# A change to a kernel

A Trainium2 kernel in raw Bass. Each change is traced through the code before it is run; then its result is given, and at the end why.

## The kernel

This version passes the check below. Parts that the changes do not touch are left out, as marked.

~~~python
from contextlib import ExitStack
from dataclasses import dataclass
import numpy as np
import concourse.bass as bass
from concourse import mybir
ALU = mybir.AluOpType
ACT = mybir.ActivationFunctionType
AX = mybir.AxisListType
F32 = mybir.dt.float32
F32R = mybir.dt.float32r
F16 = mybir.dt.float16
I32 = mybir.dt.int32
U32 = mybir.dt.uint32
P = 128
N = 1250
D = 1024
HW = 512
KT = D // P
NT = -(-N // P)
LAST = N - (NT - 1) * P
# ... lines 21 to 47 left out
KVW = FA * FA + 1
I_FF = 352
# ... lines 50 to 52 left out
START = 1
# ... lines 54 to 59 left out
NH = H_UP
NSTEP = NT * NH
class Chain:
    def __init__(self, eng, sem, base=0):
        self.eng, self.sem, self.base, self.n = eng, sem, base, 0
    def step(self, ins):
        ins.then_inc(self.sem, 1)
        self.n += 1
        self.eng.wait_ge(self.sem, self.base + self.n)
def need(eng, sem, count):
    if not (isinstance(count, int) and count <= 0):
        eng.wait_ge(sem, count)
# ... lines 72 to 75 left out
KEYS_FROM = 20
# ... lines 77 to 99 left out
def gather_items():
    items, counts = [], [0, 0]
    for g in range(NG):
        each = OVER[g] + PLANES[g]
        for t in range(NT):
            over_at = [each * c // OVER[g] for c in range(OVER[g])]
            for at in range(each):
                over = at in over_at
                part = over_at.index(at) if over else at - sum(a < at for a in over_at)
# ... lines 109 to 124 left out
def gps_layer(nc, x, src, dst, edge_type_8, weight, root, bias, w_gate, b_gate, gamma, w_q, w_kv,
              w_out, ff_gate, ff_up, ff_down, out):
    with ExitStack() as ctx:
        def sem(name):
            return ctx.enter_context(nc.semaphore(name))
        def keep(name, shape, dt):
            return ctx.enter_context(nc.sbuf_tensor(name, shape, dt))
        def stage_tensors(*specs):
            with ExitStack() as st:
                return [st.enter_context(nc.sbuf_tensor(*spec)) for spec in specs]
# ... lines 135 to 148 left out
        before = keep("before", [P, P], F32)
# ... lines 150 to 161 left out
        shift = keep("shift", [P, NT], F32)
# ... lines 163 to 165 left out
        stats2 = keep("stats2", [P, 2 * NT, 6], F32)
# ... lines 167 to 170 left out
        rstd_1 = keep("rstd_1", [P, NT], F32)
# ... lines 172 to 181 left out
        unfit = keep("unfit", [P, 1], F32)
# ... lines 183 to 194 left out
        _, ZBIAS = stage_tensors(("below_z_bias", [P, 4 * P], F32), ("z_bias", [P, D], F32))
# ... lines 196 to 198 left out
        U = keep("U", [P, NT, D], F32)
# ... lines 200 to 208 left out
        TH = keep("TH", [P, 2, KT, P], F32R)
        TL = keep("TL", [P, 2, KT, P], F32R)
        WG_H, WG_L, WD_H, T2H, T2L, HF, HP, HSC, _, NAT, _, WD_L, YO, _, XF = stage_tensors(
# ... lines 212 to 219 left out
        WH = keep("WH", [P, 2, KT, HW], F32R)
# ... lines 221 to 226 left out
        US0, US1, XD, ZD, MD, US2, ROUND_KEYS, ROUND_AT = stage_tensors(
# ... lines 228 to 230 left out
        US = (US0, US1, US2)
# ... lines 232 to 235 left out
        ps = ctx.enter_context(nc.psum_tensor("ps", [P, 8, 512], F32))
# ... lines 237 to 240 left out
        KVS = [KVS_[:, 0], KVS_[:, 1], KVS_[:, 2], KV_LAST[:]]
        QT = KVM[:].rearrange("p b e -> p (b e)")[:, 0:4 * P].rearrange("p (g n) -> p g n", g=4)
# ... lines 243 to 295 left out
        f_ready = [sem(f"f_ready{half}") for half in range(2)]
# ... lines 297 to 338 left out
        rest_ready = sem("rest_ready")
        prod_d = sem("prod_d")
        gate_copied = sem("gate_copied")
        dve_d = sem("dve_d")
        x2_ready = sem("x2_ready")
        mv2_ready = sem("mv2_ready")
# ... lines 345 to 347 left out
        wt_hi = sem("wt_hi")
        wt_lo = sem("wt_lo")
# ... lines 350 to 357 left out
        th_e = sem("th_e")
        tl_e = sem("tl_e")
        gu_ps = sem("gu_ps")
# ... lines 361 to 363 left out
        th2 = sem("th2")
        tl2 = sem("tl2")
        down_ps = sem("down_ps")
        y_ready = sem("y_ready")
        y_out = [sem(f"y_out{s}") for s in range(2)]
# ... lines 369 to 371 left out
        WO = flat_a[:, 0:D]
        TMPQ = flat_b[:, 0:2 * DH * FA].rearrange("p (h j e) -> p h j e", h=2, e=FA)
        KVL = flat_b[:, 2 * FA * FA:2 * FA * FA + 2 * KVW].rearrange("p (b e) -> p b e", b=2)
# ... lines 375 to 381 left out
        def key_features(eng, s, half, ready):
            h = slice(4 * half, 4 * half + 4)
            vt = VT[:, h, :]
            key = QK[:, s, HID:2 * HID].rearrange("p (h j) -> p h j", h=HEADS)[:, h, :]
            eng.tensor_tensor(F[half][:, :, 1:FA, :], key.unsqueeze(3).broadcast_to([P, 4, DH, FA]),
                              vt.unsqueeze(2).broadcast_to([P, 4, DH, FA]), ALU.mult)
            eng.tensor_copy(F[half][:, :, 0, :], vt).then_inc(ready, 1)
# ... lines 389 to 404 left out
        def ev_home(n):
# ... lines 406 to 408 left out
            if h < H_ROOT:
                r, b = (h - H_REL) // 2, (h - H_REL) % 2
                g = max(g for g in range(NG) if r >= GROUPS[g][0])
                return y_d[g][bass.ds(NP * (r - GROUPS[g][0]) + t * P, P), HW * b:HW * b + HW]
# ... lines 413 to 415 left out
        def raw_rows(h, k):
            b = slice(HW * ((h - 1) % 2), HW * ((h - 1) % 2) + HW)
            r = slice(k * P, (k + 1) * P)
# ... lines 419 to 424 left out
            return w_gate[r, b]
        def stored_sum(eng, rd, i):
            eng.wait_ge(acc_out[i % 2], 16 * (NBK // 2) * rd + 16 * (i // 2 + 1 + NT // 2))
        def agg_bank(i):
            return 2 * (i % 2)
# ... lines 430 to 445 stand in the diff
        def down_blocks(n):
            b = wt_bank(n)
            return ps[:, b:b + 2, :].rearrange("p b (k n) -> p (b k) n", n=2 * P)
        def wt_parts(n):
            m, a, h, w = NAT_TILES[n]
            got = two_banks(wt_bank(n))
            if m < 2:
                c = slice(I_FF * m + a, I_FF * m + a + h)
                return [(WG_H[:, :, c], WG_L[:, :, c], got[:, :, 0:h])]
            c = slice(a, a + h)
            got = down_blocks(n)
            return [(WD_H[:, 0:2, c], WD_L[:, 0:2, c], got[:, 0:2, :]),
                    (WD_H[0:96, 2, c], WD_L[0:96, 2, c], got[0:96, 2, :])]
        def fp4_scales(v, ch, x_, sc, sign=1):
# ... lines 460 to 468 left out
        def quantize(v, ch, x_, tmp, sc):
# ... lines 470 to 475 left out
            ch.step(v.tensor_tensor(x_, x_, tmp, ALU.subtract))
            return v.tensor_tensor(xb, xb, sc[:, 0].unsqueeze(2).broadcast_to(w), ALU.mult)
        QSTEPS = 8
        def more_rounds(eng, body, first=None):
            eng.wait_ge(rounds_ready, 1)
            n = eng.value_load(rounds[:], min_val=1, max_val=ROUNDS_MAX + 1)
            with eng.If(n > 1):
                if first is not None:
                    first()
                with eng.Fori(1, n) as rd:
                    body(rd)
# ... lines 487 to 502 left out
        def _(sp):
            sp.sem_inc(y_out[0], START)
            sp.sem_inc(y_out[1], START)
# ... lines 506 to 508 left out
            def load_x(t):
                n = P if t < NT - 1 else LAST
# ... lines 511 to 574 left out
            def store_sum(rd, i):
                sp.wait_ge(acc_done, NBK * rd + i + 1 + START)
# ... lines 577 to 586 left out
            def load_gate_rows(t):
# ... lines 588 to 590 left out
                sp.dma_start(ZD[:, t % 2, :], z_d[rows(t), :]).then_inc(tile_in[t % 2], 16)
            def load_mix_rows(t):
                sp.wait_ge(mix_out[t % 2], 16 * (t // 2 + 1))
                sp.dma_start(MD[:, t % 2, :], mix_d[rows(t), :]).then_inc(tile_in[t % 2], 16)
            for n in range(NSTEP + 1):
# ... lines 596 to 618 left out
                if n == NSTEP - 6:
                    sp.wait_ge(prod, NSTEP - NT + 2)
                    load_u(1, 0)
                    load_u(1, 1)
                if n == NSTEP - 4:
                    sp.wait_ge(prod, NSTEP - NT + 4)
                    load_rows(0)
                    load_rows(1)
                if n == NSTEP - 2:
                    sp.wait_ge(prod, NSTEP - NT + 6)
                    load_gate_rows(0)
                    load_gate_rows(1)
                if n == NSTEP:
                    sp.wait_ge(prod, NSTEP - NT + 8)
                    load_mix_rows(0)
                    load_mix_rows(1)
            sp.wait_ge(prod, NSTEP - NT + 9)
# ... lines 636 to 662 left out
            for t in range(2, NT):
                if t < NT - 1:
                    load_u(n_rounds, t + 1)
                sp.wait_ge(x2_ready, t - 1)
# ... lines 667 to 679 left out
            sp.wait_ge(wq_out, 48 * R)
            for n in range(4):
                load_nat(n)
            for n in range(4, len(NAT_TILES)):
                sp.wait_ge(wt_ps, n - 3)
# ... lines 685 to 695 stand in the diff
            ch = Chain(pool, pool_c)
            g.memset(ident[:], 0.0)
            g.memset(before[:], 1.0)
            g.memset(head_mask[:], 1.0)
            ch.step(g.memset(valid[:], 1.0))
# ... lines 701 to 704 left out
            lch = Chain(pool, pool_ln)
            def row_scales(n):
                a, b = LN_TILES[n]
                tiles, many = slice(a, b), slice(0, b - a)
# ... lines 709 to 711 left out
                lch.step(g.tensor_tensor(shift[:, tiles], mv1[:, tiles, 0], rstd[:, tiles], ALU.mult))
                g.tensor_scalar(shift[:, tiles], shift[:, tiles], -1.0, None, ALU.mult).then_inc(ln_rstd, 1)
# ... lines 714 to 718 left out
            def low_rows(q):
# ... lines 720 to 722 left out
                g.tensor_tensor(WL[:, h % 2, k, 0:w], RAW[:, q % 4, 0:w],
                                WH[:, h % 2, k, 0:w].bitcast(F32), ALU.subtract).then_inc(w_lo, 1)
# ... lines 725 to 777 left out
            def gather(m):
# ... lines 779 to 786 left out
                fetch_rows(m.index % RING, m.column, m.group).then_inc(xg_in[m.index % RING], 16)
# ... lines 788 to 846 left out
            def rest(t):
# ... lines 848 to 850 left out
                g.tensor_tensor(MD[:, s, :], MD[:, s, :], XN[s], ALU.add).then_inc(rest_ready, 1)
            def second_rstd(n, tiles):
                pool.wait_ge(mv2_ready, n)
# ... lines 854 to 860 left out
            second_rstd(1, slice(0, 4))
# ... lines 862 to 878 left out
            rest(NT - 1)
            second_rstd(2, slice(4, NT - 2))
            rescaled(1)
            scaled(2)
            for t in range(2, NT):
# ... lines 884 to 890 stand in the diff
            dve.sem_inc(tl2, START)
            dve.sem_inc(y_ready, START)
            dve.sem_inc(acc_done, START)
            dve.sem_inc(oh_lo, FIRST)
            dve.sem_inc(oh_dve, EC)
            dve.sem_inc(dve_list, 16)
            v = nc.vector
            lnch = Chain(dve, dve_ln)
            def row_stats(t):
                s = t % 5
                dve.wait_ge(x_in[x_slot(t)], 16 * (t // 6 + 1))
                v.bn_stats(stats[:, s, 0, :], xs(t)[:, 0:512])
                lnch.step(v.bn_stats(stats[:, s, 1, :], xs(t)[:, 512:D]))
                v.bn_aggr(mv1[:, t, :], stats[:, s].rearrange("p a b -> p (a b)")).then_inc(ln_stats, 1)
            def first_low(q):
                dve.wait_ge(w_hi, q + 1)
                v.scalar_tensor_tensor(WL[:, 0, q, 0:3 * HID], raw(q), gam[:, q:q + 1],
                                       WH[:, 0, q, 0:3 * HID].bitcast(F32), ALU.mult,
                                       ALU.subtract).then_inc(w_lo, 1)
            def row_norms(n):
                tiles = slice(*LN_TILES[n])
                dve.wait_ge(ln_rstd, 2 * n + 2)
                v.reciprocal(qkv_scale[:, tiles], norms[:, tiles])
            def lo_x(t):
                if t in [a for a, b in LN_TILES]:
                    row_norms([a for a, b in LN_TILES].index(t))
                dve.wait_ge(xth_ready, t + 1)
                v.tensor_tensor(XTL[:, t], two_banks(2 * (t % 2)), XTH[:, t].bitcast(F32),
                                ALU.subtract).then_inc(xtl_ready, 1)
# ... lines 920 to 957 left out
            edge_chain = Chain(dve, dve_e)
            again_chain = Chain(dve, dve_again)
# ... lines 960 to 1247 left out
            def round_results(rd):
# ... lines 1249 to 1253 left out
                steps = lambda w, a: (sums[:, a + 1:a + w + 1], sums[:, a:a + w])
# ... lines 1255 to 1269 left out
                for j in range(NG):
                    now = slice(CHUNK0[j], CHUNK0[j] + NT * GCB[j])
                    at = v.scalar_tensor_tensor(
# ... lines 1273 to 1299 left out
            def key_parts():
                dve.wait_ge(key_done, NT)
                dve.wait_ge(kvm_ready, 3)
                for b in range(2):
                    part = v.scalar_tensor_tensor(KVL[:, b, :], ps[:, 2 + b, 0:KVW], parity[:, b:b + 1],
                                                  KVM[:, b, :].bitcast(F32), ALU.mult, ALU.subtract)
                part.then_inc(kv_parts, 1)
# ... lines 1307 to 1313 left out
            def query_low(t):
                s = t % 2
                dve.wait_ge(q_hi, t + 1)
                v.scalar_tensor_tensor(QS[:, :, 2, :], QK[:, s, 0:HID].rearrange("p (g i) -> p g i", g=4),
                                       DH ** -0.5, QS[:, :, 0, :], ALU.mult,
                                       ALU.subtract).then_inc(q_lo, 1)
# ... lines 1320 to 1356 left out
            def left_over(m):
# ... lines 1358 to 1361 left out
                v.scalar_tensor_tensor(OLO[:], XG[:, m.index % RING, :].bitcast(F32), weight_list[:, m.column:m.column + 1],
                                       OHI[:].bitcast(F32), ALU.mult, ALU.subtract).then_inc(oh_lo, 1)
            def plane(m):
                acc, base = ACCS[m.sum % 2], ACCS[m.sum % 2]
                dve.wait_ge(xg_in[m.index % RING], 16 * (m.index // RING + 1))
                if m.part > 0:
                    dve.wait_ge(plane_done, m.count)
                elif m.group == 0:
# ... lines 1370 to 1375 left out
                v.scalar_tensor_tensor(acc[:], XG[:, m.index % RING, :].bitcast(F32),
# ... lines 1377 to 1390 left out
            def edge_chunk(rd, q):
# ... lines 1392 to 1395 left out
                v.scalar_tensor_tensor(rows_, rows_.bitcast(F32), weight_list[:, q:q + 1],
                                       OHI[:].bitcast(F32), ALU.mult, ALU.subtract).then_inc(oh_lo, 1)
# ... lines 1398 to 1403 left out
            def evacuate_gate(n):
                h, t, s = n // NT, n % NT, n % 4
                b = h - H_GATE
                dve.wait_ge(prod, n + 1)
                dve.wait_ge(ev, n)
                dve.wait_ge(ev_out[s], 16 * (n // 4))
                v.tensor_tensor(ev_slot(s), ps[:, prod_bank(n), :], ZBIAS[:, HW * b:HW * b + HW],
                                ALU.add).then_inc(ev, 1)
            dve.wait_ge(mix_ps, NT)
            v.tensor_scalar(rstd_1[:], rstd[:], 1.0, None, ALU.add)
            for n in range(min(AGG_FROM[0], QUANT_FROM) - 1, NSTEP):
                if n - 1 == NT * H_GATE:
                    dve.wait_ge(bgate_in, 16)
                if n - 1 >= NT * H_GATE:
                    evacuate_gate(n - 1)
# ... lines 1419 to 1426 left out
                if 0 <= r < R and at in (2, 3, 5):
                    m = (2, 3, 5).index(at)
                    if m == 0:
                        dve.wait_ge(wq_in, 48 * (r + 1))
                    ch = Chain(dve, dve_q, (3 * r + m) * QSTEPS)
# ... lines 1432 to 1437 stand in the diff
                for t in range(NT):
                    dve.wait_ge(base_in[t % 2], 16 * (t // 2 + 1))
                    v.tensor_tensor(ACCS[t % 2][:], ACCS[t % 2][:], BIASB[:], ALU.add).then_inc(base_done, 1)
                edge_words_again()
                edge_ranks()
                count_edges()
            def round_dve(rd):
# ... lines 1445 to 1447 left out
                with dve.Fori(0, EC // 4) as i:
                    for s in range(4):
                        list_column(EC * rd + EC + 4 * i + s, s, bass.ds(4 * i + s, 1))
                round_results(rd)
                for j in range(NG):
                    dve.wait_ge(weights_in[j], 16 * NT * GCB[j] * rd + 16 * NT * OVER[j])
                for q in range(NCH):
                    edge_chunk(rd, q)
                    g, t, c = chunk_tile(q)
                    if c == 0 and q > 0:
# ... lines 1458 to 1490 stand in the diff
                return mv
            def xf_begin(t):
                s = t % 2
                dve.wait_ge(xf_normed, t + 1)
                ch = Chain(dve, dve_x[0], 3 * t)
                ch.step(fp4_scales(v, ch, xf_tile(t), XSC[:, s], -1))
            def xf_round(t):
                xf = xf_tile(t)
                dve.wait_ge(magic_ready, t + 1)
                ch = Chain(dve, dve_x[1], t)
                ch.step(v.scalar_tensor_tensor(xf, XP[:], ROUND_MAGIC, xf, ALU.max, ALU.add))
                v.scalar_tensor_tensor(xf, XP[:], ROUND_MAGIC, xf, ALU.max, ALU.subtract).then_inc(x_rounded, 1)
            def lo_xf(t):
                s = t % 2
                dve.wait_ge(th_e, t + 1)
                v.tensor_tensor(TL[:, s], two_banks(0), TH[:, s].bitcast(F32), ALU.subtract).then_inc(tl_e, 1)
            def hidden(t):
                s = t % 2
                dve.wait_ge(silu_ready, t + 1)
                ch = Chain(dve, dve_h, (QSTEPS + 1) * t)
                ch.step(v.tensor_tensor(HF[:], HF[:], ps[:, 3 + 2 * s, 0:I_FF], ALU.mult))
                quantize(v, ch, HF[:], HP[:], HSC[:, :, 0:I_FF // QB]).then_inc(h_ready, 1)
                dve.wait_ge(h_ready, t + 1)
            def lo_hidden(t):
                s = t % 2
                dve.wait_ge(th2, 2 * t + 2)
                got = ps[:, 2 + 2 * s, 0:3 * P].rearrange("p (c n) -> p c n", n=P)
                v.tensor_tensor(T2L[:, 0:2], got[:, 0:2], T2H[:, 0:2].bitcast(F32), ALU.subtract)
                v.tensor_tensor(T2L[0:96, 2], got[0:96, 2], T2H[0:96, 2].bitcast(F32),
                                ALU.subtract).then_inc(tl2, 1)
            def residual(t):
                s = t % 2
                dve.wait_ge(down_ps, t + 1 + START)
# ... lines 1524 to 1529 stand in the diff
                    for hi, lo, got in wt_parts(n):
                        wt = v.tensor_tensor(lo, got, hi.bitcast(F32), ALU.subtract)
                    wt.then_inc(wt_lo, 1)
# ... lines 1533 to 1539 stand in the diff
                if t == 5:
                    xf_begin(0)
                if t == 6:
# ... lines 1543 to 1580 stand in the diff
                pe.sem_inc(count, START)
            pe.sem_inc(agg_used, FIRST)
            pe.sem_inc(oh_used, EC)
            t_ = nc.tensor
            pe.wait_ge(ident_ready, 1)
            def transpose_x(t):
                pe.wait_ge(xn_ready, t + 1)
                need(pe, xtl_ready, t - 1)
                for k in range(KT):
                    mm = t_.transpose(two_banks(2 * (t % 2))[:, k, :], xs(t)[:, k * P:(k + 1) * P], ident[:])
                mm.then_inc(xt_ps, 1)
            def product(n, beside):
                h, t = n // NT, n % NT
                s, w, bank = h % 2, w_cols(h), prod_bank(n)
                if h == 0:
                    pe.wait_ge(xtl_ready, t + 1)
                need(pe, ev, n - 3)
                for k in range(KT):
                    if t == 0:
                        pe.wait_ge(w_lo, KT * h + k + 1)
                    for j, (a, b) in enumerate(((XTH, WH), (XTH, WL), (XTL, WH))):
                        mm = t_.matmul(ps[:, bank, 0:w], a[:, t, k, :], b[:, s, k, 0:w],
                                       start=(k == 0 and j == 0), stop=(k == KT - 1 and j == 2))
                    if k < KT - 1:
                        beside(n, k)
                mm.then_inc(prod, 1)
                beside(n, KT - 1)
            def edge_offsets():
                pe.wait_ge(tot_ready, 1)
                t_.matmul(ps[0:EP, 0, 0:NBK], before[0:EP, 0:EP], e_tot[0:EP, :], start=True, stop=True)
                t_.matmul(ps[:, 0, NBK:2 * NBK], ones[0:EP, :], e_tot[0:EP, :], start=True,
                          stop=True).then_inc(off_ps, 1)
            def run_ends_t(level):
                pe.wait_ge(run_ready, 2 * level + 1)
                if level == 0:
                    pe.wait_ge(consts, NCONST)
                    t_.matmul(ps[0:EP, 0, 3 * P:3 * P + 1], ones[0:EP, 0:EP], unsorted[0:EP, 0:1], start=True,
                              stop=True)
                t_.transpose(ps[0:NG, 0, 0:EP], run_ends[0:EP, 0:NG], ident[0:EP, 0:EP])
                t_.transpose(ps[0:NG, 0, P:P + EP], run_ends[0:EP, NG:2 * NG],
                             ident[0:EP, 0:EP]).then_inc(run_ps, 1)
            def run_carry_t(level):
                pe.wait_ge(run_ready, 2 * level + 2)
                t_.transpose(ps[0:EP, 0, 2 * P:2 * P + NG], flat_a[0:NG, 2 * P:2 * P + EP],
                             ident[0:NG, 0:NG]).then_inc(run_ps, 1)
            def bucket_totals():
                pe.wait_ge(totals_ready, 1)
                t_.matmul(ps[:, 0, 0:NBK], ones[0:EP, :], e_tot[0:EP, :], start=True, stop=True)
                t_.matmul(ps[:, 0, NBK:NBK + 1], ones[0:EP, :], unfit[0:EP, :], start=True,
                          stop=True).then_inc(totals_ps, 1)
            def open_left():
                pe.wait_ge(consts, NCONST)
                t_.matmul(ps[:, 1, 0:NB], zeros16[:], iota[:, 0:NB], start=True, stop=False, skip_group_check=True)
            def count_left(q):
# ... lines 1635 to 1637 left out
                t_.matmul(ps[:, 1, t:NB:NT], LEFT16[:, q % 8, :], LEFT_REL[:, q, :], start=False, stop=False,
                          skip_group_check=True).then_inc(left_used, 1)
            def close_left():
                t_.matmul(ps[:, 1, 0:NB], zeros16[:], iota[:, 0:NB], start=False, stop=True,
                          skip_group_check=True).then_inc(left_ps, 1)
            def open_lists():
                two = iota[:, 0:SW].unsqueeze(1).broadcast_to([P, 2, SW])
                t_.matmul(ps[:, 0, 0:2 * SW], zeros16[:], two, start=True, stop=False, skip_group_check=True)
            def list_column(c, s):
                pe.wait_ge(oh_dve, c + 1)
                pe.wait_ge(oh_act, c + 1)
                t_.matmul(ps[:, 0, 0:SW], oh_src(s), oh_chunk(s), start=False, stop=False,
# ... lines 1650 to 1660 left out
            def key_heads(t, half):
                s = t % 2
                pe.wait_ge(f_ready[half], t + 1)
# ... lines 1664 to 1672 left out
            def query_t(t):
                pe.wait_ge(q_lo, t + 1)
                need(pe, q_copied, t)
                for g in range(4):
                    mm = t_.transpose(ps[0:96, 0, P * g:P * (g + 1)],
                                      QS[:, g].rearrange("p j i -> p (j i)"), ident[:])
                mm.then_inc(q_ps, 1)
            def query_heads(t, group):
# ... lines 1681 to 1686 left out
                for b in range(2):
                    mm = t_.matmul(ps[:, 2 + b, 0:KVW], QT[0:96, group, :], KVS[group][0:96, b, :],
                                   start=True, stop=True)
                mm.then_inc(g_ps, 1)
            def attention_t(t):
                pe.wait_ge(attn_ready, t + 1)
                t_.transpose(ps[:, 3, 3 * P:4 * P], AT[:], ident[:]).then_inc(attn_ps, 1)
            def mix(t):
                pe.wait_ge(attn_copied, t + 1)
                pe.wait_ge(wo_in, 16)
                for b in range(2):
                    mm = t_.matmul(ps[:, 2 + b, :], ATT[:], WO[:, 512 * b:512 * b + 512], start=True,
                                   stop=True)
                mm.then_inc(mix_ps, 1)
            def sum_rows(low, one_hot, bank, first, last):
                for j, part in enumerate((OHI[:], low)):
                    for b in range(2):
                        mm = t_.matmul(ps[:, bank + b, :], S1H[:, one_hot, :], part[:, 512 * b:512 * b + 512],
                                       start=(first and j == 0), stop=(last and j == 1))
                return mm
            def aggregate(m):
                if m.part == 0:
                    need(pe, acc_done, m.sum - 1 + START)
                pe.wait_ge(oh_lo, FIRST + m.count + 1)
                sum_rows(OLO[:], m.count % 4, agg_bank(m.sum), m.part == 0,
                         m.part == OVER[m.group] - 1).then_inc(agg_used, 1)
            def aggregate_round(rd, q):
                g, t, c = chunk_tile(q)
                i = NT * g + t
                if c == 0:
                    pe.wait_ge(acc_done, NBK * rd + i - 1 + START)
# ... lines 1718 to 1720 left out
            def beside(n, k):
                if 1 <= n < NT - 1 and k == TRANSPOSE_AT[n]:
                    transpose_x(n + 1)
                if (n, k) in RUNS_AT:
                    level, back = divmod(RUNS_AT.index((n, k)), 2)
# ... lines 1726 to 1738 left out
                t, half = divmod(n - KEYS_FROM, 2)
                if 0 <= t < NT and k == 4:
                    key_heads(t, half)
# ... lines 1742 to 1744 left out
                if 0 <= t < NT:
                    if (at, k) == (0, 4):
                        query_t(t)
                    if (at, k) in QUERY_PLACES:
                        query_heads(t, QUERY_PLACES.index((at, k)))
                    if (at, k) == (2, 6):
                        attention_t(t)
                if AGGREGATES_AT[n]:
                    every = KT // len(AGGREGATES_AT[n])
                    if k % every == every - 1 and k // every < len(AGGREGATES_AT[n]):
# ... lines 1755 to 1761 stand in the diff
                pe.wait_ge(words_ready, rd + 2)
                open_lists()
                with pe.Fori(0, EC // 4) as i:
                    for s in range(4):
                        list_column(EC * rd + EC + 4 * i + s, s)
# ... lines 1767 to 1769 left out
            def first_pe():
                pe.wait_ge(acc_done, NBK + START)
                edge_offsets()
                pe.wait_ge(words_ready, 2)
                t_.matmul(ps[:, 1, 0:SB], zeros16[:], iota[:, 0:SB], start=True, stop=False, skip_group_check=True)
                with pe.Fori(0, EC // 4) as i:
                    for s in range(4):
                        pe.wait_ge(oh_dve, EC + 4 * i + s + 1)
                        pe.wait_ge(oh_act, EC + 4 * i + s + 1)
                        t_.matmul(ps[:, 1, 0:SB], oh_dst(s), oh_bk(s), start=False, stop=False,
                                  skip_group_check=True).then_inc(oh_used, 1)
                t_.matmul(ps[:, 1, 0:SB], zeros16[:], iota[:, 0:SB], start=False, stop=True,
                          skip_group_check=True).then_inc(left_ps, 1)
            n_rounds = more_rounds(pe, round_pe, first_pe)
            def transpose_u(t):
                if t < 2:
                    pe.wait_ge(acc_done, NBK * n_rounds + t)
                pe.wait_ge(u_in[t % 3], 16 * n_rounds + 16 * (t // 3))
                need(pe, tl_d, t - 1)
                for k in range(KT):
                    mm = t_.transpose(two_banks(2 * (t % 2))[:, k, :], US[t % 3][:, k * P:(k + 1) * P],
                                      ident[:])
                mm.then_inc(ut_ps, 1)
            def gate_high(t, b):
                s, h = t % 2, NH + b
                if b == 0:
                    pe.wait_ge(th_d, t + 1)
                    need(pe, gate_copied, t - 1)
                if t == 0:
                    pe.wait_ge(ev, NSTEP - 1 + b)
                for k in range(KT):
                    if t == 0:
                        pe.wait_ge(w_lo, KT * h + k + 1)
                    for j, w in enumerate((WH, WL)):
                        t_.matmul(ps[:, 4 + 2 * s + b, :], TH[:, s, k, :], w[:, h % 2, k, :],
                                  start=(k == 0 and j == 0), stop=False)
            def gate_low(t, b):
                s, h = t % 2, NH + b
                if b == 0:
                    pe.wait_ge(tl_d, t + 1)
                for k in range(KT):
                    mm = t_.matmul(ps[:, 4 + 2 * s + b, :], TL[:, s, k, :], WH[:, h % 2, k, :], start=False,
                                   stop=(k == KT - 1))
                return mm
# ... lines 1814 to 1823 stand in the diff
            transpose_u(2)
            gate_half(1, 1).then_inc(prod_d, 1)
            for t in range(2, NT):
                if t < NT - 1:
                    transpose_u(t + 1)
                gate_half(t, 0)
                gate_half(t, 1).then_inc(prod_d, 1)
            def transpose_xf(t, s):
                pe.wait_ge(xf_ready, t + 1)
                XFT = xf_tile(t)
                if not (isinstance(t, int) and t < 1):
                    pe.wait_ge(tl_e, t)
                for k in range(KT):
                    mm = t_.transpose(two_banks(0)[:, k, :], XFT[:, k * P:(k + 1) * P], ident[:])
                mm.then_inc(xft_ps, 1)
            def gate_up(t, s, between=None):
                pe.wait_ge(th_e, t + 1)
                if t >= 2:
                    pe.wait_ge(tl2, t - 1 + START)
                for n, (a, w) in enumerate(((TH, WG_H), (TH, WG_L), (TL, WG_H))):
                    if n == 2:
                        pe.wait_ge(tl_e, t + 1)
                    for k in range(KT):
                        for b in range(2):
                            mm = t_.matmul(ps[:, 2 + 2 * s + b, 0:I_FF], a[:, s, k, :],
                                           w[:, k, I_FF * b:I_FF * (b + 1)],
                                           start=(k == 0 and n == 0), stop=(k == KT - 1 and n == 2))
# ... lines 1851 to 1873 stand in the diff
                if ahead:
                    transpose_xf(t + 1, 1 - s)
                down(t - 1, 1 - s)
            def transpose_weights(tiles):
                for n in tiles:
                    m, a, h, w = NAT_TILES[n]
                    pe.wait_ge(nat_in[n % 4], 16 * (n // 4 + 1))
                    if n == 1:
                        pe.wait_ge(gate_copied, NT - 1)
# ... lines 1883 to 1889 stand in the diff
                        pe.wait_ge(tl_e, 2)
                    if n == 9:
                        pe.wait_ge(wt_lo, 8)
                    b = wt_bank(n)
                    if m < 2:
                        for k in range(KT):
                            mm = t_.transpose(two_banks(b)[:, k, 0:h], NAT[0:h, n % 4, k * P:(k + 1) * P],
                                              ident[0:h, 0:h])
                    else:
                        for a in range(2):
                            for c, cw in CHUNKS:
                                mm = t_.transpose(down_blocks(n)[0:cw, c, P * a:P * (a + 1)],
# ... lines 1902 to 1924 stand in the diff
            act.sem_inc(oh_hi, FIRST)
            act.sem_inc(oh_act, EC)
            def hi_row(q):
                h, k = q // KT, q % KT
                w = w_cols(h)
# ... lines 1930 to 1939 left out
            def norm_x(t):
                n = max(n for n, (a, b) in enumerate(LN_TILES) if t >= a)
                act.wait_ge(ln_rstd, 2 * n + 1)
                a.activation(xs(t), xs(t), ACT.Identity, scale=rstd[:, t:t + 1],
                             bias=shift[:, t:t + 1]).then_inc(xn_ready, 1)
# ... lines 1945 to 1968 left out
            def key_sums():
# ... lines 1970 to 1978 left out
                for g in range(4):
                    pair = slice(2 * DH * g, 2 * DH * (g + 1))
# ... lines 1981 to 2007 left out
            def left_over_hi(m):
                slot = m.index % RING
                act.wait_ge(xg_in[slot], 16 * (m.index // RING + 1))
# ... lines 2011 to 2080 left out
            def first_act():
                act.wait_ge(words_ready, 2)
                with act.Fori(0, EC // 4) as i:
                    for s in range(4):
                        act.wait_ge(oh_used, EC + 4 * i + s - 3)
                        a.activation(oh_bk(s), iota[0:EP, 0:SB], ACT.Sign,
                                     bias=ew[0:EP, BQ, bass.ds(4 * i + s, 1)]).then_inc(oh_act, 1)
            n_rounds = more_rounds(act, round_act, first_act)
            def hi_u(t):
# ... lines 2090 to 2095 left out
                a.activation(TH[:, s], two_banks(2 * s), ACT.Copy).then_inc(th_d, 1)
            def tile_terms(t):
                s = t % 2
                if t == 0:
                    act.wait_ge(wq_out, 48 * R)
                    for n in range(NSTEP - 4, NSTEP):
                        act.wait_ge(ev_out[n % 4], ev_stores(n))
                need(act, x2_ready, t - 1)
                act.wait_ge(tile_in[s], 48 * (t // 2) + 48)
                a.activation(XN[s], XD[:, s, :], ACT.Identity, scale=rstd_1[:, t:t + 1],
                             bias=shift[:, t:t + 1]).then_inc(xn_d, 1)
                a.activation(EV[:, s, :], US[t % 3][:], ACT.Tanh).then_inc(tanh_ready, 1)
            hi_u(0)
            evacuate(NSTEP - 1)
# ... lines 2110 to 2118 left out
            def norm_xf(t):
# ... lines 2120 to 2125 left out
                a.activation(xf_tile(t), U[:, t, :], ACT.Identity, scale=rstd2[:, t:t + 1],
                             bias=shift2[:, t:t + 1]).then_inc(xf_normed, 1)
            def magic(t):
                need(act, x_rounded, t)
                act.wait_ge(y_scaled, t + 1)
                if t == 0:
                    act.wait_ge(acc_out[0], 16 * (NBK // 2) * n_rounds + 16 * (NT // 2))
                a.activation(XP[:], xf_tile(t), ACT.Abs, scale=2.0 ** 22).then_inc(magic_ready, 1)
            def hi_xf(t):
                s = t % 2
                act.wait_ge(xft_ps, t + 1)
                need(act, gu_ps, t - 1)
                a.activation(TH[:, s], two_banks(0), ACT.Copy).then_inc(th_e, 1)
            def silu(t):
                s = t % 2
                act.wait_ge(gu_ps, t + 1)
                if t >= 1:
                    act.wait_ge(ht_ps, t + START)
                a.activation(HF[:], ps[:, 2 + 2 * s, 0:I_FF], ACT.Silu).then_inc(silu_ready, 1)
            def hi_hidden(t):
                s = t % 2
                act.wait_ge(ht_ps, t + 1 + START)
                if t >= 1:
                    act.wait_ge(down_ps, t + START)
                got = ps[:, 2 + 2 * s, 0:3 * P].rearrange("p (c n) -> p c n", n=P)
                a.activation(T2H[:, 0:2], got[:, 0:2], ACT.Copy).then_inc(th2, 1)
                a.activation(T2H[0:96, 2], got[0:96, 2], ACT.Copy).then_inc(th2, 1)
            def hi_weights(tiles):
                for n in tiles:
                    act.wait_ge(wt_ps, n + 1)
                    for hi, lo, got in wt_parts(n):
                        a.activation(hi, got, ACT.Copy).then_inc(wt_hi, 1)
            for t in range(2, NT):
                hi_u(t)
                tile_terms(t)
                if t == 5:
                    norm_xf(0)
                if t == 7:
                    magic(0)
# ... lines 2165 to 2180 stand in the diff
                    hi_xf(t + 1)
                silu(t)
                if t + 2 < NT:
                    magic(t + 2)
                if t + 3 < NT:
# ... lines 2186 to 2200 left out
~~~

## The check

Each version is built for the chip and then run in the instruction-level simulator with its race detector on. The run must end, and the outputs must be finite and agree with the reference within bounds. A version can fail by a data race, a semaphore race, a deadlock, NaN or inf, wrong values, a read of memory that it has not written, or a refusal by the build. The simulator fills memory that was never written with NaN and refuses most reads of bytes that still belong to an earlier tile.

## Change 1, to the kernel above

~~~diff
--- before.py
+++ after.py
@@ -430,16 +430,10 @@
         NAT_TILES = [(m, a, min(P, I_FF - a), D) for m in range(2) for a in range(0, I_FF, P)] + \
             [(2, a, 2 * P, I_FF) for a in range(0, D, 2 * P)]
         CHUNKS = [(c, min(P, I_FF - P * c)) for c in range(3)]
-        def in_tiles(eng, body, steady):
-            with eng.Fori(0, steady) as i:
-                for s in range(2):
-                    body(2 * i + s, s)
-            for t in range(2 * steady, NT):
-                body(t, t % 2)
         def wt_count(n):
             return n + max(n - 6, 0)
         def wt_bank(n):
-            return (2, 4, 0)[n % 3] if n < 6 else (6, 6, 0, 6)[n - 6]
+            return (2, 4, 0, 4, 0, 4)[n] if n < 6 else (6, 6, 0, 6)[n - 6]
         XP = ACC0
         def xf_tile(t):
             return XF[:, (t + 1) % 2, :]
@@ -685,11 +679,19 @@
                 load_nat(n)
             def store(t, s):
                 sp.wait_ge(y_ready, t + 1 + START)
-                n = LAST if isinstance(t, int) and t == NT - 1 else P
-                sp.dma_start(out[bass.ds(t * P, n), :], YO[0:n, s, :]).then_inc(y_out[s], 16)
-            in_tiles(sp, store, NT // 2 - 1)
-            for s in range(2):
-                sp.wait_ge(y_out[s], 16 * NT // 2 + START)
+                sp.dma_start(out[bass.ds(t * P, P), :], YO[:, s, :]).then_inc(y_out[s], 16)
+            def store_half(t, b):
+                half = slice(512 * b, 512 * b + 512)
+                sp.wait_ge(y_ready, t + 1 + b + START)
+                sp.dma_start(out[t * P:t * P + LAST, half], YO[0:LAST, t % 2, half]).then_inc(y_out[t % 2], 16)
+            with sp.Fori(0, NT // 2 - 1) as i:
+                for s in range(2):
+                    store(2 * i + s, s)
+            store(NT - 2, 0)
+            for b in range(2):
+                store_half(NT - 1, b)
+            sp.wait_ge(y_out[0], 16 * (NT // 2) + START)
+            sp.wait_ge(y_out[1], 16 * (NT // 2 + 1) + START)
         @block.gpsimd
         def _(pool):
             g = nc.gpsimd
@@ -884,7 +886,7 @@
                 rescaled(t)
                 if t + 1 < NT:
                     scaled(t + 1)
-                if t == 2:
+                if t == 5:
                     second_rstd(3, slice(NT - 2, NT))
         @block.vector
         def _(dve):
@@ -1432,6 +1434,7 @@
                     quantize(v, ch, WQI[:, m, :], WQT[:], WQS).then_inc(wq_done, 1)
                     dve.wait_ge(wq_done, 3 * r + m + 1)
             finish(NBK - 1)
+            evacuate_gate(NSTEP - 1)
             def first_dve():
                 dve.wait_ge(wq_out, 48 * R)
                 dve.wait_ge(bias_in, 32)
@@ -1458,33 +1461,41 @@
                         add_sums(rd, NT * g + t - 1)
                 add_sums(rd, NBK - 1)
             n_rounds = more_rounds(dve, round_dve, first_dve)
-            evacuate_gate(NSTEP - 1)
             def lo_u(t):
                 dve.wait_ge(th_d, t + 1)
                 v.tensor_tensor(TL[:, t % 2], two_banks(2 * (t % 2)), TH[:, t % 2].bitcast(F32),
                                 ALU.subtract).then_inc(tl_d, 1)
-            def gate_products(t):
+            def gate_first(t):
                 s = t % 2
                 ev_ = EV[:, s, :]
                 dve.wait_ge(tanh_ready, t + 1)
                 v.scalar_tensor_tensor(ev_, XD[:, s, :], rstd[:, t:t + 1], ev_, ALU.mult,
                                        ALU.subtract).then_inc(dve_d, 1)
+            def gate_second(t):
+                s = t % 2
                 dve.wait_ge(prod_d, t + 1)
                 v.tensor_tensor(ZD[:, s, :], two_rows(4 + 2 * s), ZD[:, s, :], ALU.add).then_inc(gate_copied, 1)
-            def gate_sums(t):
+            def gate_sum(t, part):
                 s = t % 2
                 ev_ = EV[:, s, :]
-                steps = 3 * t + (2 if t == NT - 2 else 1)
-                dve.wait_ge(dve_d, steps)
-                dve.wait_ge(gate_copied, t + 1)
-                ch = Chain(dve, dve_d, steps)
-                ch.step(v.scalar_tensor_tensor(ev_, ev_, shift[:, t:t + 1], ZD[:, s, :], ALU.add, ALU.mult))
-                dve.wait_ge(rest_ready, t + 1)
-                ch.step(v.tensor_tensor(U[:, t, :], MD[:, s, :], ev_, ALU.subtract))
-                for b in range(2):
-                    st = v.bn_stats(stats2[:, 2 * t + b, :], U[:, t, 512 * b:512 * b + 512])
-                st.then_inc(x2_ready, 1)
-                dve.wait_ge(x2_ready, t + 1)
+                if part == 0:
+                    dve.wait_ge(dve_d, 3 * t + 1)
+                    dve.wait_ge(gate_copied, t + 1)
+                    v.scalar_tensor_tensor(ev_, ev_, shift[:, t:t + 1], ZD[:, s, :], ALU.add,
+                                           ALU.mult).then_inc(dve_d, 1)
+                elif part == 1:
+                    dve.wait_ge(dve_d, 3 * t + 2)
+                    dve.wait_ge(rest_ready, t + 1)
+                    v.tensor_tensor(U[:, t, :], MD[:, s, :], ev_, ALU.subtract).then_inc(dve_d, 1)
+                else:
+                    dve.wait_ge(dve_d, 3 * t + 3)
+                    for b in range(2):
+                        st = v.bn_stats(stats2[:, 2 * t + b, :], U[:, t, 512 * b:512 * b + 512])
+                    st.then_inc(x2_ready, 1)
+                    dve.wait_ge(x2_ready, t + 1)
+            def gate_sums(t):
+                for part in range(3):
+                    gate_sum(t, part)
             def second_stats(tiles):
                 for t in tiles:
                     mv = v.bn_aggr(mv2[:, t, :], stats2[:, 2 * t:2 * t + 2, :].rearrange("p a b -> p (a b)"))
@@ -1524,6 +1535,12 @@
                 if t >= 2:
                     dve.wait_ge(y_out[s], 8 * (t - s) + START)
                 v.tensor_tensor(YO[:, s, :], two_rows(6), U[:, t, :], ALU.add).then_inc(y_ready, 1)
+            def residual_half(t, b):
+                s, half = t % 2, slice(512 * b, 512 * b + 512)
+                dve.wait_ge(down_ps, t + 1 + b + START)
+                if b == 0:
+                    dve.wait_ge(y_out[s], 8 * (t - s) + START)
+                v.tensor_tensor(YO[:, s, half], ps[:, 6 + b, :], U[:, t, half], ALU.add).then_inc(y_ready, 1)
             def lo_weights(tiles):
                 for n in tiles:
                     dve.wait_ge(wt_hi, wt_count(n) + (1 if NAT_TILES[n][0] < 2 else 2))
@@ -1533,7 +1550,8 @@
             lo_u(0)
             for t in range(NT - 2):
                 lo_u(t + 1)
-                gate_products(t)
+                gate_first(t)
+                gate_second(t)
                 gate_sums(t)
                 if t in (3, NT - 3):
                     second_stats(range(t - 3, t + 1)).then_inc(mv2_ready, 1)
@@ -1543,38 +1561,42 @@
                     xf_round(0)
             lo_u(NT - 1)
             xf_begin(1)
-            gate_products(NT - 2)
+            gate_first(NT - 2)
+            gate_second(NT - 2)
+            gate_sums(NT - 2)
+            xf_round(1)
+            gate_first(NT - 1)
+            gate_second(NT - 1)
             lo_xf(0)
-            lo_weights(range(0, 6))
-            xf_round(1)
-            gate_products(NT - 1)
+            lo_weights([0, 1, 2])
             xf_begin(2)
-            gate_sums(NT - 2)
+            lo_weights([3, 4, 5])
+            lo_xf(1)
             lo_weights([6])
-            lo_xf(1)
+            xf_round(2)
+            lo_weights([7])
             hidden(0)
-            lo_weights([7, 8])
-            xf_round(2)
-            lo_weights([9])
+            lo_weights([8, 9])
+            xf_begin(3)
             lo_hidden(0)
-            xf_begin(3)
-            gate_sums(NT - 1)
-            second_stats(range(NT - 2, NT)).then_inc(mv2_ready, 1)
-            lo_xf(2)
             for t in range(2, NT):
+                hidden(t - 1)
+                lo_xf(t)
                 if t + 1 < NT:
                     xf_round(t + 1)
-                hidden(t - 1)
                 residual(t - 2)
                 if t + 2 < NT:
                     xf_begin(t + 2)
                 lo_hidden(t - 1)
-                if t + 1 < NT:
-                    lo_xf(t + 1)
+                if t < 5:
+                    gate_sum(NT - 1, t - 2)
+                if t == 4:
+                    second_stats(range(NT - 2, NT)).then_inc(mv2_ready, 1)
             hidden(NT - 1)
             residual(NT - 2)
             lo_hidden(NT - 1)
-            residual(NT - 1)
+            for b in range(2):
+                residual_half(NT - 1, b)
         @block.tensor
         def _(pe):
             for count in (down_ps, ht_ps):
@@ -1755,7 +1777,7 @@
                         aggregate(AGGREGATES_AT[n][k // every])
             transpose_x(0)
             transpose_x(1)
-            for n in range(NSTEP - 1):
+            for n in range(NSTEP):
                 product(n, beside)
             def round_pe(rd):
                 pe.wait_ge(acc_done, NBK * rd + START)
@@ -1814,10 +1836,8 @@
             def gate_half(t, b):
                 gate_high(t, b)
                 return gate_low(t, b)
-            def beside_last(n, k):
-                if k in (3, 6):
-                    transpose_u((3, 6).index(k))
-            product(NSTEP - 1, beside_last)
+            transpose_u(0)
+            transpose_u(1)
             gate_half(0, 0)
             gate_half(1, 0)
             gate_half(0, 1).then_inc(prod_d, 1)
@@ -1851,23 +1871,50 @@
                     if n < 2 and between is not None:
                         between(n)
                 mm.then_inc(gu_ps, 1)
+            def gate_up_first(b, n):
+                a, w = ((TH, WG_H), (TL, WG_H), (TH, WG_L))[n]
+                if n == 0:
+                    pe.wait_ge(th_e, 1)
+                    pe.wait_ge(wt_hi, wt_count(3 * (b + 1)))
+                    pe.wait_ge(wt_lo, 1)
+                if n == 1:
+                    pe.wait_ge(tl_e, 1)
+                if n == 2:
+                    pe.wait_ge(wt_lo, 3 * (b + 1))
+                for k in range(KT):
+                    mm = t_.matmul(ps[:, 2 + b, 0:I_FF], a[:, 0, k, :], w[:, k, I_FF * b:I_FF * (b + 1)],
+                                   start=(k == 0 and n == 0), stop=(k == KT - 1 and n == 2))
+                return mm
             def transpose_h(t, s):
                 pe.wait_ge(h_ready, t + 1)
                 for c, w in CHUNKS:
                     mm = t_.transpose(ps[0:w, 2 + 2 * s, P * c:P * (c + 1)], HF[:, P * c:P * c + w], ident[:])
                 mm.then_inc(ht_ps, 1)
             def down(t, s):
-                pe.wait_ge(th2, 2 * t + 2)
+                pe.wait_ge(th2, 2 * t + 1)
                 if t >= 1:
                     pe.wait_ge(y_ready, t + START)
                 for n, (a, wt) in enumerate(((T2H, WD_H), (T2H, WD_L), (T2L, WD_H))):
                     if n == 2:
                         pe.wait_ge(tl2, t + 1 + START)
                     for c, w in CHUNKS:
+                        if n == 0 and c == 2:
+                            pe.wait_ge(th2, 2 * t + 2)
                         for b in range(2):
                             mm = t_.matmul(ps[:, 6 + b, :], a[0:w, c, :], wt[0:w, c, 512 * b:512 * b + 512],
                                            start=(c == 0 and n == 0), stop=(c == 2 and n == 2))
                 mm.then_inc(down_ps, 1)
+            def down_last(t, s):
+                pe.wait_ge(y_ready, t + START)
+                for b in range(2):
+                    for n, (a, wt) in enumerate(((T2H, WD_H), (T2H, WD_L), (T2L, WD_H))):
+                        if n == 2:
+                            pe.wait_ge(tl2, t + 1 + START)
+                        for c, w in CHUNKS:
+                            pe.wait_ge(th2, 2 * t + (2 if c == 2 else 1))
+                            mm = t_.matmul(ps[:, 6 + b, :], a[0:w, c, :], wt[0:w, c, 512 * b:512 * b + 512],
+                                           start=(c == 0 and n == 0), stop=(c == 2 and n == 2))
+                    mm.then_inc(down_ps, 1)
             def body(t, s, ahead=True):
                 gate_up(t, s)
                 transpose_h(t - 1, 1 - s)
@@ -1883,7 +1930,7 @@
                     if n == 2:
                         pe.wait_ge(tl_e, 1)
                     if 3 <= n < 6:
-                        pe.wait_ge(wt_lo, n - 2)
+                        pe.wait_ge(wt_lo, n - 1)
                     if n == 7:
                         pe.wait_ge(wt_lo, 7)
                     if n == 8:
@@ -1902,23 +1949,32 @@
                                                   NAT[:, n % 4, I_FF * a + P * c:I_FF * a + P * c + cw], ident[:])
                     mm.then_inc(wt_ps, 1)
             transpose_xf(0, 0)
-            transpose_weights(range(0, 6))
-            pe.wait_ge(wt_lo, 6)
-            gate_up(0, 0)
+            transpose_weights([0, 1, 2])
+            gate_up_first(0, 0)
+            transpose_weights([3])
+            gate_up_first(0, 1)
+            transpose_weights([4])
+            gate_up_first(0, 2)
+            transpose_weights([5])
+            pe.wait_ge(wt_lo, 5)
+            transpose_xf(1, 1)
+            gate_up_first(1, 0)
             pe.wait_ge(gate_copied, NT)
             transpose_weights([6])
-            transpose_xf(1, 1)
-            gate_up(1, 1, lambda n: transpose_weights([7 + n]))
-            transpose_weights([9])
+            gate_up_first(1, 1)
+            gate_up_first(1, 2).then_inc(gu_ps, 1)
+            transpose_weights([7])
+            gate_up(1, 1, lambda n: transpose_weights([8 + n]))
             transpose_h(0, 0)
+            pe.wait_ge(wt_lo, 9)
+            transpose_xf(2, 0)
             pe.wait_ge(wt_lo, len(NAT_TILES))
             down(0, 0)
-            transpose_xf(2, 0)
             for t in range(2, NT - 1):
                 body(t, t % 2)
             body(9, 1, False)
             transpose_h(NT - 1, 1)
-            down(NT - 1, 1)
+            down_last(NT - 1, 1)
         @block.scalar
         def _(act):
             a = nc.scalar
@@ -2165,16 +2221,18 @@
                 if t == NT - 2:
                     norm_xf(1)
             magic(1)
+            a.activation(rstd_1[:, 0:1], rstd_1[:, 0:1], ACT.Silu)
             hi_xf(0)
-            hi_weights(range(0, 6))
+            hi_weights([0, 1, 2])
             norm_xf(2)
+            hi_weights([3, 4, 5])
+            hi_xf(1)
             hi_weights([6])
-            hi_xf(1)
+            magic(2)
             silu(0)
-            magic(2)
-            hi_weights([7, 8])
+            hi_weights([7])
             norm_xf(3)
-            hi_weights([9])
+            hi_weights([8, 9])
             for t in range(1, NT):
                 hi_hidden(t - 1)
                 if t + 1 < NT:
~~~

### Trace

1. The hunks in diff order.
- `in_tiles` goes; `wt_bank(n)` for n<6 becomes 2,4,0,4,0,4.
- SP: explicit `store` loop, `store_half` for tile 9, new final `y_out` waits.
- Pool: `second_rstd(3)` moves from t==2 to t==5.
- DVE: `evacuate_gate(NSTEP - 1)` moves before the rounds; the gate functions are split (`dve_d`, `gate_copied`, `x2_ready`); `residual_half`; the closing sequence is reordered.
- PE: `product(NSTEP - 1, beside)` moves before the rounds; `transpose_u(0/1)` stand alone; `gate_up_first` (banks 2, 3), finer `th2` waits, `down_last` (banks 6, 7), `wt_lo` wait n-1, new interleaving.
- ACT: a one-column Silu on `rstd_1`, and a reordering.

2. Weight tiles, banks. Tile 0 fills banks 2-3, tile 1 4-5, tile 2 0-1, tile 3 4-5, tile 4 0-1, tile 5 4-5. Does a tile overwrite a pair still being read? Tile 3 waits `wt_lo` 2 (tile 1 read), tile 4 waits 3 (tile 2), tile 5 waits 4 (tile 3). `transpose_xf(1, 1)` into banks 0-1 has `wt_lo` 5 (tile 4). Each lo follows its hi, so ACT is finished too. Tile 1 still has `gate_copied` 9 for banks 4-5. Tile 2 has `tl_e` 1.

3. `gate_up_first`. Bank 2 was read for tile 0; `wt_lo` 1 covers it. Operands for b=0: `wt_count(3)`=3 gives WG_H columns 0:352, and `wt_lo` 3 gives WG_L before n==2. For b=1: `wt_hi` 6, `wt_lo` 6. Start is only at k=0,n=0 and stop at k=7,n=2, each in its own bank. The Trainium skill (PSUM) puts the clearing of written-bits at one bank by quadrant, so opening bank 3 leaves bank 2 alone. All three products are formed. `gu_ps` rises once, on the last matmul, and matmuls complete in program order.

4. `gate_up(1, 1, ...)` writes banks 4-5, last holding tile 5; `wt_lo` 6 in `gate_up_first(1, 2)` came earlier on PE. Tile 6 uses banks 6-7 after `gate_copied` 10. Tile 7 waits `wt_lo` 7, tile 8 in banks 0-1 waits `tl_e` 2, tile 9 in 6-7 waits `wt_lo` 8. `transpose_xf(2, 0)` waits `wt_lo` 9, and `down(0, 0)` waits 10.

5. Is there a cycle in the opening section? PE: xf0, w0-2, up(0), w3, w4, w5, xf1, w6, rest of up(0), w7, up(1) with w8 and w9, h0, xf2, down0. ACT: hi_xf0, hi0-2, norm2, hi3-5, hi_xf1, hi6, magic2, silu0, hi7, norm3, hi8-9. DVE: lo_xf0, lo0-2, begin2, lo3-5, lo_xf1, lo6, round2, lo7, hidden0, lo8-9, begin3, lo_hidden0. w9 needs lo7, which needs hi7, after silu0, after `gu_ps` 1, which is before w7. `magic(2)` needs `x_rounded` 2, given by `xf_round(1)` before `gate_first(9)`. `xf_begin(3)` needs `norm_xf(3)`, before hi8. `transpose_xf(2)` needs round2. No printed edge points backwards.

6. Steady loop, t=2: `hidden(1)` needs `silu(1)`, which follows `hi_xf(2)` on ACT; `transpose_xf(2)` is already issued. `lo_xf(2)` overwrites TL[:,0] only after `th_e` 3, whose writer waited `gu_ps` 1. `gate_up(2)` gets `tl_e` 3, then `transpose_h(1)` feeds `hi_hidden(1)` and `lo_hidden(1)`. At t=5, `hidden(4)` needs silu(4), issued in ACT's trip 4. At t=9 no further round or begin runs, and `residual(7)` reads `down_ps` 8+START. After the loop `residual(8)` precedes `lo_hidden(9)`, which `down_last` needs: its `y_ready` 9+START is already given.

7. Split gate counts. `gate_first(8)` makes `dve_d` 25, its parts 26 and 27; `gate_first(9)` makes 28. Part 0 for t=9 waits 28, part 1 waits 29, part 2 waits 30. Does `gate_sums(8)` block? It needs `rest_ready` 9, from `rest(8)`, before `rest(9)` on Pool. `tile_terms(9)` waits `x2_ready` 8, so EV[:,1] and the earlier t=7 use are apart.

8. Late `second_stats`. `mv2_ready` 3 comes at the end of DVE trip 4. Pool reaches `second_rstd(3)` after `rescaled(5)` and `scaled(6)`; `xf_round(5)` and `xf_begin(6)` both lie in trip 4 before it. The consumer `norm_xf(8)` is in ACT trip t=5. No cycle; `x2_ready` 10 orders stats2 before `bn_aggr`.

9. Do bytes of EV, ZD or MD slot 1 die too soon? `residual(0)` and `residual(1)` now write YO before parts 0 and 1 for tile 9 finish, where formerly all of `gate_sums(9)` preceded every YO write. YO comes from `stage_tensors`, which overlays memory; the pads and addresses are in left-out lines. WD_L sits directly before YO and was already written before `gate_sums(9)` in the passing kernel. US0, US1 and XD add up to 16 KiB before ZD, so WD_L (12 KiB) plus YO (8 KiB) could end at ZD[:,0], but the base is unseen. This stays open: no printed line shows an overlap.

10. Product NSTEP - 1 moved. DVE's `evacuate_gate(NSTEP - 1)` waits `prod` NSTEP, now issued before PE's rounds. `ev` 99 comes from n=98 in the DVE loop. `beside(NSTEP - 1, k)`: key_heads has t=94, no action; `AGGREGATES_AT[NSTEP - 1]` is filled in left-out lines. ACT's `evacuate(NSTEP - 1)` stays after the rounds, so slot 1 has to survive them; no printed round line writes it. `transpose_u` keeps its own `acc_done` and `u_in` waits.

11. `down` split: c<2 reads T2H[:,0:2] after `th2` 2t+1, and c=2 waits 2t+2. ACT is strict FIFO, so the first count is the first activation.

12. Tail. `down_last` raises `down_ps` to 10+START after bank 6 and 11+START after bank 7; `residual_half` waits exactly those. DVE reads bank 6 while PE writes bank 7: different banks. Slot 1 stores t=1,3,5,7 give 64, matching 8*(9-1). `y_ready` reaches 10 and 11 plus START. Final `y_out[0]`: five stores, 80; `y_out[1]`: 64+32=96. LAST is 98, and the halves cover 1024 columns.

13. Silu reads and rewrites `rstd_1[:,0]` in SBUF, fp32, legal on ACT. Its last reader is `tile_terms(0)`, whose result passed through `rest_ready` and `x2_ready` waits long before. DVE wrote it before that.

14. The counts and banks close. The riskiest access is the YO write of `residual(0)` ahead of tile 9's sums; its placement is unprinted, while the bank reuse most likely to fail is closed by `pe.wait_ge(wt_lo, n - 1)` and `pe.wait_ge(wt_lo, 5)`. The forecast is a pass, with overlay corruption (wrong values) as the remaining risk.

Verdict before the run: it passes the check (chance of passing: 77 in 100).

### Result

The version passed the check. It also gave the right result on a Trainium2 chip.

## Why change 1 passed

A near version read memory that it had not written, or went out of bounds:

~~~text
RuntimeError: Attempt to read data for sbuf tensor unfit (id: 40) accessed memory that's partially uninitialized
~~~

From that version to this one:

~~~diff
--- before.py
+++ after.py
@@ -1967,4 +1967,5 @@
             gate_up(1, 1, lambda n: transpose_weights([8 + n]))
             transpose_h(0, 0)
+            pe.wait_ge(wt_lo, 9)
             transpose_xf(2, 0)
             pe.wait_ge(wt_lo, len(NAT_TILES))
@@ -2221,5 +2222,5 @@
                     norm_xf(1)
             magic(1)
-            a.activation(unfit[:], unfit[:], ACT.Silu)
+            a.activation(rstd_1[:, 0:1], rstd_1[:, 0:1], ACT.Silu)
             hi_xf(0)
             hi_weights([0, 1, 2])
~~~

The message names `unfit`, so the rule that decides the near run is the checker's: a float activation like this one may not read bytes that were never written. The near version ran `a.activation(unfit[:], unfit[:], ACT.Silu)`. That reads all 128 partitions of a `[P, 1]` tensor, while its one printed reader is `unfit[0:EP, :]`. Its writer is left out; likely it fills only the first EP partitions, which fits "partially uninitialized".

This version reads `rstd_1[:, 0:1]`. `v.tensor_scalar(rstd_1[:], rstd[:], 1.0, None, ALU.add)` writes that on every partition, and `tile_terms(0)` already used column 0 as its scale. No printed line reads column 0 after that, so overwriting it is harmless on the printed lines.

The other differing line is `pe.wait_ge(wt_lo, 9)`. Weight tile 8 sits in banks 0 and 1, and `transpose_xf(2, 0)` writes the same banks. Its `xf_ready` and `tl_e` waits depend on DVE work (`xf_round(2)`, `lo_xf(1)`) issued before `lo_weights([8, 9])`, and `transpose_h(0, 0)` waits only for `hidden(0)`, also earlier. Count 9 means that DVE has finished tile 8, after ACT. The message does not concern this wait; what its absence alone would cause is not run.

The trace in hindsight. The forecast was right. Steps 4 and 13 bear most on it. Step 4 closes banks 0 and 1 with `wt_lo` 9. Step 13 checks the Silu's operand, but says only "DVE wrote it before that" and never that the write covers all 128 partitions, which is the point the near version missed.

Step 10 is false in "`ev` 99 comes from n=98 in the DVE loop": the last step is NSTEP - 1, not 99, and the loop's trip n=NSTEP - 1 calls `evacuate_gate(NSTEP - 2)`, which raises `ev` to NSTEP - 1.

Step 9 left the YO overlay open on unprinted shapes and addresses, and step 10 rested partly on left-out lines about the rounds. The simulator result shows no harm from either in the checked run, and the right result on the chip agrees.

To carry over. When an added warm-up instruction borrows an existing tensor, check that every partition and column it reads was written and that no later reader needs the value. When a transpose is moved into reused PSUM banks, find the wait that counts the last reader of their old contents.
